# A change to a kernel

A Trainium2 kernel in raw Bass for eight cores. Each change is traced through the code before it is run; then its result is given, and at the end why.

## The inputs

The reference program's inputs, by name, type and shape, before any split over the cores:

~~~text
x: float32 [16, 128, 256]
ctx_2048: float32 [16, 128, 256]
L0_ffn_gate_w: float32 [8, 256]
L0_ffn_gate_b: float32 [8]
L0_ffn_w1: float32 [8, 512, 256]
L0_ffn_b1: float32 [8, 512]
L0_ffn_w2: float32 [8, 256, 256]
L0_ffn_b2: float32 [8, 256]
L1_xattn_Wh: float32 [2, 128, 128]
L1_xattn_wg_w: float32 [256, 256]
L1_xattn_wo_w: float32 [256, 256]
L1_xattn_gn_gamma: float32 [256]
L1_xattn_gn_beta: float32 [256]
L1_ffn_router_w: float32 [2048, 256]
L1_ffn_router_b: float32 [2048]
L1_ffn_expert_w: float32 [8, 256, 256]
L1_ffn_expert_b: float32 [8, 256]
L2_xattn_Wq: float32 [256, 256]
L2_xattn_bq: float32 [256]
L2_xattn_Wkv: float32 [256, 512]
L2_xattn_bkv: float32 [512]
L2_xattn_Wp: float32 [256, 256]
L2_xattn_bp: float32 [256]
L2_ffn_gate_w: float32 [1024, 256]
L2_ffn_gate_b: float32 [1024]
L2_ffn_val_w: float32 [1024, 256]
L2_ffn_val_b: float32 [1024]
L2_ffn_out_w: float32 [256, 1024]
L2_ffn_out_b: float32 [256]
L3_xattn_Wq: float32 [256, 2048]
L3_xattn_Wk: float32 [256, 512]
L3_xattn_Wv: float32 [256, 512]
L3_xattn_Wo: float32 [2048, 256]
L3_xattn_q_norm_w: float32 [128]
L3_xattn_k_norm_w: float32 [128]
L3_ffn_gate_w: float32 [8, 256]
L3_ffn_shared_gate_w: float32 [1, 256]
L3_ffn_shared_gate_up_w: float32 [1408, 256]
L3_ffn_shared_down_w: float32 [256, 704]
L3_ffn_w13: float32 [8, 352, 256]
L3_ffn_w2: float32 [8, 256, 176]
~~~

## The kernel

This version passes the check below. Parts that the changes do not touch are left out, as marked.

~~~python
from contextlib import ExitStack
from concourse import mybir
F32, BF16, F16, U32, F32R = mybir.dt.float32, mybir.dt.bfloat16, mybir.dt.float16, mybir.dt.uint32, mybir.dt.float32r
ALU = mybir.AluOpType
ACT = mybir.ActivationFunctionType
AX = mybir.AxisListType
CORES = 8
P = 128
BATCH, SEQ, D = 16, 128, 256
ROWS = SEQ // CORES
T = BATCH * ROWS // P
TOK = T * P
PER = P // ROWS
KB = D // P
CT = BATCH * SEQ
CTILES = CT // P
BANK = 512
EPS_LN = 1e-5
MAGIC = 1.5 * 2.0 ** 23
class Steps:
    def __init__(self, eng, sem):
        self.eng, self.sem, self.n = eng, sem, 0
    def mark(self, ins):
        self.n += 1
        return ins.then_inc(self.sem, 1)
    def wait(self):
        self.eng.wait_ge(self.sem, self.n)
def after(eng, sem, count):
    if count > 0:
        eng.wait_ge(sem, count)
def carve(arena, start, end):
    at = [start]
    def take(dims, dt=F32, rows=P):
        n = 1
        for d in dims:
            n *= d
        words = n if dt in (F32, U32, F32R) else -(-n // 2)
        v = arena[0:rows, at[0]:at[0] + words]
        at[0] += words
        assert at[0] <= end, (at[0], end)
        if dt not in (F32, F32R):
            v = v.bitcast(dt)
        if len(dims) > 1:
            names = "abcd"[:len(dims)]
            v = v.rearrange(f"p ({' '.join(names)}) -> p {' '.join(names)}", **dict(zip(names, dims)))
        return v
    take.at = at
    return take
def build(nc, d, out):
    ctx = ExitStack()
    with ctx:
        def sem(name):
            return ctx.enter_context(nc.semaphore(name))
        def sb(name, shape, dt=F32):
            return ctx.enter_context(nc.sbuf_tensor(name, shape, dt))
        x_res = sb("x_res", [P, T, D])
        xn = sb("xn", [P, T, D])
        xnT = sb("xnT", [P, KB, TOK])
# ... lines 59 to 61 left out
        ident = sb("ident", [P, P])
# ... lines 63 to 71 left out
        ps = ctx.enter_context(nc.psum_tensor("ps", [P, 8, BANK], F32))
        A_WORDS, B_WORDS, C_WORDS = 13056, 10304, 23700
        A = sb("arena_a", [P, A_WORDS])
# ... lines 75 to 85 left out
        x_done = sem("x_done")
        ln_var, ln_rstd, ln_xn = sem("ln_var"), sem("ln_rstd"), sem("ln_xn")
        ln_tr, ln_ev = sem("ln_transposed"), sem("ln_copied")
        v_own, a_own, g_own = sem("v_own"), sem("a_own"), sem("g_own")
# ... lines 90 to 95 left out
        def load(layers_done, semaphore, *pairs, order=1):
            loads.append((layers_done, order, semaphore, pairs))
            return semaphore, 16 * len(pairs)
        def x_final(eng, k):
            eng.wait_ge(*consts) if k == 0 else eng.wait_ge(x_done, k)
        def rsqrt_gpsimd(gs, to, mean_sq, scale, eps, at=0):
# ... lines 102 to 154 left out
        def l0_attention():
            PAIRS, PT = T * PER // 2, PER // 2
            PLACES = 3
# ... lines 158 to 167 left out
            SC, TR, PV = 0, 4, 7
            TURN, PRODUCT = 2, 3
            def vector(vs):
# ... lines 171 to 182 left out
                for i in range(PAIRS + PRODUCT):
                    if i < PAIRS:
                        eng.wait_ge(sc_made, i + 1)
                        s = SC + 2 * (i % 2)
                        nc.vector.tensor_reduce(nmax[:, i, :], ps[:, s:s + 2, :].rearrange("p b (m n) -> p (b m) n", n=D),
                                                axis=AX.X, op=ALU.max, negate=True).then_inc(mx, 1)
# ... lines 189 to 193 left out
                    if i < PAIRS:
# ... lines 195 to 197 left out
                        for r in range(4):
                            to = prob[:, i % PLACES, r, :]
                            last = nc.vector.tensor_scalar(to, to, rinv[:, i, r:r + 1], None, ALU.mult)
# ... lines 201 to 203 left out
            def gpsimd(gs):
# ... lines 205 to 210 left out
                halves = "p k (g e c) -> p k g e c"
# ... lines 212 to 214 left out
            def scalar(ss):
                eng = ss.eng
                for i in range(PAIRS + TURN):
                    if i < PAIRS:
                        eng.wait_ge(mx, i + 1)
                        after(eng, tr, i - PLACES + 1)
                        for r in range(4):
                            last = nc.scalar.activation(prob[:, i % PLACES, r, :],
                                                        ps[:, SC + 2 * (i % 2) + r // KB, r % KB * D:(r % KB + 1) * D], ACT.Exp,
                                                        bias=nmax[:, i, r:r + 1], accum_out=sums[:, i, r:r + 1])
# ... lines 225 to 231 left out
            def tensor(ts):
# ... lines 233 to 258 left out
                def product(i):
                    t, e, pairs = unit(i)
                    if i == 0:
                        eng.wait_ge(masked, 4)
                    eng.wait_ge(cp_v, i + 1)
                    eng.wait_ge(cp_a, i + 1)
                    for nb in range(KB):
                        for n, rows in enumerate(pairs):
                            m = nc.tensor.matmul(ps[rows, PV, t * D:(t + 1) * D], vt_eo[:, nb, e, t * P + rows.start:t * P + rows.stop], probT[:, n, nb, :],
                                                 start=e == 0 and nb == 0, stop=e == 1 and nb == KB - 1)
                    m.then_inc(pv, 1)
# ... lines 270 to 288 left out
        def experts(name, k, weights, down, take_in, take, small_after, NB, E, act_scale, biased, done, blocks_done, between,
# ... lines 290 to 294 left out
            small = [(gate, d[name + "_gate"]), (sel, d[name + "_sel"])]
            if biased:
                gate_b, ba, bb = take_in([E]), take_in([NB]), take_in([NB])
# ... lines 298 to 304 left out
            lg, top, place = take([T, E]), take([T, 8]), take([T, 8], U32)
# ... lines 306 to 311 left out
            AB, SLOTS, WE, OUT, MISC = 0, 3, 3, 4, LN_BANK
# ... lines 313 to 454 left out
            def scalar(ss):
# ... lines 456 to 472 left out
                for b in range(NB):
# ... lines 474 to 478 left out
                    nc.scalar.activation(sg[:, b % 2, :], ps[:, AB + b % SLOTS, 0:TOK], ACT.Sigmoid, scale=act_scale,
                                         bias=ba_s[:, b:b + 1] if biased else 0.0).then_inc(sig, 1)
# ... lines 481 to 486 left out
            def tensor(ts):
# ... lines 488 to 497 left out
                def products(b):
                    after(eng, ym, block(b - SLOTS + 1))
                    eng.wait_ge(rests, rests_before + w_step(b))
                    eng.wait_ge(vector_parts, vector_before + 1)
                    for n in range(2):
                        for kb in range(KB):
                            m = three(ps[:, AB + b % SLOTS, n * TOK:(n + 1) * TOK], [part[:, b % DEEP, n, kb, :] for part in (w_h, w_l)],
                                      [part[:, kb, :] for part in (x_h, x_l)], kb == 0, kb == KB - 1)
                    m.then_inc(ab, 1)
                def rows(b):
                    after(eng, ym, block(b))
                    nc.tensor.matmul(ps[:, WE, 0:TOK], sel[:, b, :], wT, start=True, stop=True).then_inc(web, 1)
                def down_(b):
# ... lines 511 to 513 left out
                    for j in range(T):
                        to = ps[:, OUT, j * D:(j + 1) * D]
# ... lines 516 to 546 left out
        def l0_ffn():
            NB = 16
# ... lines 549 to 555 left out
        def l3_ffn():
            NB = 17
# ... lines 558 to 566 left out
        def l1_attention():
            H, EPS_GN = 2, 1e-3
# ... lines 569 to 573 left out
            w_in = load(0, sem("a1_weights"), (wh, d["a1_wh"]), (whT, d["a1_whT"]), (wg, d["a1_wg"]), (wo, d["a1_wo"]),
                        (gamma, d["a1_gamma"].broadcast_to([P, D])), (beta, d["a1_beta"].broadcast_to([P, D])), order=2)
            ctx_in = load(2, sem("a1_context"), (ctx_nat, d["ctx"]))
            qT, q2T, cT = take([H, TOK]), take([H, TOK]), take([H, TOK])
# ... lines 578 to 580 left out
            GROUPS = 4
            WIDE = P // GROUPS
            DEEP = BATCH // GROUPS
            attT = take([H, WIDE])
            pick = take([ROWS])
            decay_in = load(2, sem("a1_decay"), (decay, d["a1_decay"]), (pick, d["a1_pick"]), order=0)
# ... lines 587 to 592 left out
            Q, Q2, GB, ST, OB, GT, PR = 0, 1, 2, 3, 0, 3, 1
# ... lines 594 to 598 left out
            cm, cc, cc_v = sem("a1_mixed"), sem("a1_mixed_copied"), sem("a1_mixed_copied_v")
            var_made, rstd_made = sem("a1_var"), sem("a1_rstd")
            gated_made, g_tr, g_cp, pr = sem("a1_gated"), sem("a1_gated_transposed"), sem("a1_gated_copied"), sem("a1_projected")
            def both(bank):
                return ps[:, bank, :].rearrange("p (h t) -> p h t", h=2)
            def vector(vs):
# ... lines 605 to 624 left out
                eng.wait_ge(cm, 2)
# ... lines 626 to 636 left out
                for t in range(T):
                    last = nc.vector.bn_aggr(out=gn_mv[:, t, :], in_=gn_st[:, t, :])
                last.then_inc(var_made, 1)
                eng.wait_ge(rstd_made, 1)
                for t in range(T):
# ... lines 642 to 646 left out
                    nc.vector.tensor_tensor(gated[:, t, :], nrm[:, t, :], shift[:, t, :], ALU.add).then_inc(gated_made, 1)
                for n in range(VCH, KB * VCH):
                    values_largest(vs, n)
                for t in range(T):
                    eng.wait_ge(pr, t + 1)
                    last = nc.vector.tensor_tensor(x_res[:, t, :], x_res[:, t, :], ps[:, PR + t, 0:D], ALU.add)
                last.then_inc(x_done, 1)
# ... lines 654 to 661 left out
            def scalar(ss):
# ... lines 663 to 667 left out
                nc.scalar.activation(qT, both(Q), ACT.Copy).then_inc(copied, 1)
                keys_scalar(ss, 5, True)
                eng.wait_ge(made, Q2_MADE)
                nc.scalar.activation(q2T, both(Q2), ACT.Copy).then_inc(copied, 1)
                keys_scalar(ss, 5, False)
                nc.scalar.activation(gates, both(GB), ACT.Relu).then_inc(copied, 1)
                eng.wait_ge(made, SUMS_MADE)
                nc.scalar.activation(sums_by_group, ps[:, ST, 0:H * P], ACT.Copy).then_inc(copied, 1)
# ... lines 676 to 680 left out
                eng.wait_ge(cm, 1)
                nc.scalar.activation(mixed[:, 0, :, :].rearrange("p k c -> p (k c)"), ps[:, MIXED[0], :], ACT.Copy).then_inc(cc, 1)
                for h in range(H):
                    eng.wait_ge(cm, 3 + h)
                    nc.scalar.activation(cT[:, h, :].rearrange("p (g k s) -> p g k s", g=GROUPS, k=DEEP),
                                         ps[:, TURNED_MIXED[h], :].rearrange("p (k g s) -> p g k s", k=DEEP, g=GROUPS)[:, :, :, 0:ROWS], ACT.Copy
                                         ).then_inc(cc, 1)
# ... lines 688 to 696 left out
            def tensor(ts):
# ... lines 698 to 718 left out
                for h in range(H):
                    for k in range(DEEP):
                        for g in range(GROUPS):
                            b = k * GROUPS + g
                            wide = min(WIDE, TOK - b * ROWS)
# ... lines 724 to 729 left out
                nc.tensor.matmul(ps[0:ROWS, ST, H * P:2 * H * P], pick, sums_by_group, start=True, stop=True).then_inc(sm, 1)
# ... lines 731 to 740 left out
                for h in range(H):
# ... lines 742 to 744 left out
                    m.then_inc(cm, 1)
                turn_staged(6, 1)
                for h in range(H):
                    eng.wait_ge((cc, cc_v)[h], 1)
                    for k in range(DEEP):
                        m = nc.tensor.transpose(ps[:, TURNED_MIXED[h], k * P:(k + 1) * P], mixed[:, h, k, :], ident[:])
                    m.then_inc(cm, 1)
                eng.wait_ge(cc, 1 + H)
                for t in range(T):
                    for h in range(H):
                        m = nc.tensor.matmul(ps[:, OB, t * D + h * P:t * D + (h + 1) * P], cT[:, h, t * P:(t + 1) * P], wh[:, h, :],
                                             start=True, stop=True)
                m.then_inc(om, 1)
                for t in range(T):
                    eng.wait_ge(gated_made, t + 1)
                    for kb in range(KB):
                        m = nc.tensor.transpose(ps[:, GT + t, kb * P:(kb + 1) * P], gated[:, t, kb * P:(kb + 1) * P], ident[:])
                    m.then_inc(g_tr, 1)
                    if t == 0:
                        turn_staged(7, 0)
                for t in range(T):
                    eng.wait_ge(g_cp, t + 1)
                    for kb in range(KB):
                        m = nc.tensor.matmul(ps[:, PR + t, 0:D], gatedT[:, kb, t * P:(t + 1) * P], wo[:, kb, :],
                                             start=kb == 0, stop=kb == KB - 1)
                    if t == 0:
                        m.then_inc(pr, 1)
                m.then_inc(pr, 1)
                turn_staged(7, 1)
            return tensor, scalar, vector, gpsimd
        def l1_ffn():
# ... lines 776 to 817 stand in the diff
                    nc.vector.tensor_tensor(mid2, h[:, :, 0, :], h[:, :, 1, :], ALU.min)
# ... lines 819 to 938 stand in the diff
        TINY = 1e-8
        K2 = carve(C, 0, KEEP2)
        a2_kT = K2([HPAIRS, CT], BF16)
        a2_vi = K2([CTILES, D], F16)
        a2_qT = K2([H2, TOK], BF16)
        a2_wq, a2_wkv, a2_wp = K2([KB, D]), K2([KB, 2 * D]), K2([KB, D])
        a2_bq, a2_bk, a2_bp = K2([D]), K2([D]), K2([D])
        a2_vT = C[:, 8192:8192 + KB * CT].rearrange("p (k t) -> p k t", k=KB)
        S2 = carve(C, STAGE, SCR)
        a2_a, a2_b = S2([T * H2, E2]), S2([2, T * H2, E2])
        SLOT = 64
        a2_stage = [S2([T * HPAIRS, 2, SLOT], BF16) for _ in range(2)]
        a2_parts = [s[:, :, :, 0:3 * E2].rearrange("p n q (i e) -> p n q i e", i=3) for s in a2_stage]
        a2_step, a2_rec = S2([T * H2]), S2([T * H2])
        a2_bv = S2([KB])
        a2_vmax, a2_vstep, a2_vrec = S2([KB]), S2([KB]), S2([KB])
        a2_vmaxes = S2([KB, CT // BANK])
        a2_in = load(0, sem("a2_weights"), (a2_wq, d["a2_wq"]), (a2_wkv, d["a2_wkv"]), (a2_wp, d["a2_wp"]),
                     (a2_bq, d["a2_bq"].broadcast_to([P, D])), (a2_bk, d["a2_bk"].broadcast_to([P, D])),
                     (a2_bp, d["a2_bp"].broadcast_to([P, D])), (a2_bv, d["a2_bv"]), order=0.5)
# ... lines 959 to 964 left out
        vm, vc, vq, vt_tn, vt_cp, wp_ok = (sem("a2_" + s) for s in ("values", "values_copied", "values_quantised", "values_turned",
# ... lines 966 to 972 left out
        def quantise(vs, u, bias_row, scale):
# ... lines 974 to 976 left out
            nc.vector.tensor_tensor(a2_a.rearrange("p (j h) e -> p j (h e)", j=T), ps[:, PROJ, :].rearrange("p (j c) -> p j c", c=D),
                                    bias_row.unsqueeze(1).broadcast_to([P, T, D]), ALU.add).then_inc(kread, 1)
# ... lines 979 to 998 left out
        def keys_scalar(ss, u, first):
            eng = ss.eng
            if first:
# ... lines 1002 to 1005 left out
                nc.scalar.activation(staged(u, 0), a2_b_pairs(u), ACT.Copy).then_inc(kp0, 1)
            else:
                eng.wait_ge(kr1, u + 1)
                nc.scalar.activation(staged(u, 1), a2_b_pairs(u), ACT.Copy).then_inc(kp1, 1)
# ... lines 1010 to 1017 left out
        def keys_gpsimd(gs, u, first):
            eng = gs.eng
            if first:
                eng.wait_ge(kp0, u + 1)
                nc.gpsimd.tensor_tensor(a2_b_pairs(u), a2_b_pairs(u), staged(u, 0), ALU.subtract).then_inc(kr1, 1)
            else:
                eng.wait_ge(kp1, u + 1)
                nc.gpsimd.tensor_tensor(staged(u, 2), a2_b_pairs(u), staged(u, 1), ALU.subtract).then_inc(kp2, 1)
# ... lines 1026 to 1097 left out
        VQ_WORDS = KB * CT // 2
# ... lines 1099 to 1104 left out
        def values_vector(vs):
            eng = vs.eng
            vs.mark(nc.vector.tensor_reduce(a2_vmax, a2_vmaxes, axis=AX.X, op=ALU.max))
            vs.wait()
            vs.mark(nc.vector.tensor_scalar(a2_vstep, a2_vmax, 1.0 / 127.0, TINY, ALU.mult, ALU.max))
            vs.wait()
            vs.mark(nc.vector.reciprocal(a2_vrec, a2_vstep))
            vs.wait()
            for kb in range(KB):
                vs.mark(nc.vector.tensor_scalar(a2_vT[:, kb, :], a2_vT[:, kb, :], a2_vrec[:, kb:kb + 1], MAGIC, ALU.mult, ALU.add))
                last = nc.vector.tensor_scalar(a2_wp[:, kb, :], a2_wp[:, kb, :], a2_vstep[:, kb:kb + 1], None, ALU.mult)
            last.then_inc(wp_ok, 1)
            vs.wait()
            nc.vector.tensor_scalar(a2_vq, a2_vT, MAGIC, None, ALU.subtract).then_inc(vq, 1)
        VFILL = 4
        def values_turn(n):
            nc.tensor.wait_ge(vq, 1)
            if n == 0:
                nc.tensor.wait_ge(kcp, CTILES)
                nc.tensor.wait_ge(kread, UNITS)
            after(nc.tensor, vt_cp, n - 1)
            for k in range(VFILL):
                for kb in range(KB):
                    c = n * VFILL + k
                    m = nc.tensor.transpose(banked(PROJ + n % 2, F16)[:, (k * KB + kb) * P:(k * KB + kb + 1) * P],
                                            a2_vq[:, kb, c * P:(c + 1) * P], ident_hf[:])
            m.then_inc(vt_tn, 1)
        def values_turned_scalar(ss, n):
            ss.eng.wait_ge(vt_tn, n + 1)
            nc.scalar.activation(a2_vi[:, n * VFILL:(n + 1) * VFILL, :].rearrange("p c e -> p (c e)"), banked(PROJ + n % 2, F16), ACT.Copy
                                 ).then_inc(vt_cp, 1)
        def l2_attention():
            LEVELS = 255.0
            N, HALVES, HALF, PLACES = H2 * T, 2, CT // 2, 3
# ... lines 1139 to 1144 left out
            bias, less_first, first = take([2, HALVES]), take([T, H2]), take([T, H2])
# ... lines 1146 to 1154 left out
            sm, bm, em, fm = sem("a2_scores"), sem("a2_bias"), sem("a2_exp"), sem("a2_first_factor")
# ... lines 1156 to 1160 left out
            QU = UNITS
# ... lines 1162 to 1164 left out
            def part(n, half, buffer):
# ... lines 1166 to 1187 left out
            def q_rows(q, j):
                rows = slice(q * SLOT, q * SLOT + 3 * E2)
                return (a2_qT.rearrange("p (n q) t -> p n q t", q=2)[rows, :, q, j * P:(j + 1) * P],
                        banked(TURNED, BF16).rearrange("p (n t) -> p n t", n=HPAIRS)[rows, :, :])
            def vector(vs):
# ... lines 1193 to 1204 left out
                for j in range(T):
                    eng.wait_ge(ktn, CTILES + j + 1)
                    to, src = q_rows(1, j)
                    nc.vector.tensor_copy(to, src).then_inc(qcp, 1)
                for i in range(N + 4):
# ... lines 1210 to 1214 left out
                    if i < N:
                        h, j = divmod(i, T)
                        for half, start in enumerate((START, bias[:, i % 2, 0:1])):
                            eng.wait_ge(sm, HALVES * i + half + 1)
                            after(eng, bm, HALVES * i + half)
                            nc.vector.tensor_scalar(scaled, score(i, half), nsq[:, j, h:h + 1], start, ALU.mult, ALU.min,
                                                    accum_out=bias[:, i % 2, half:half + 1]).then_inc(bm, 1)
# ... lines 1222 to 1245 left out
            def scalar(ss):
# ... lines 1247 to 1250 left out
                for q in range(2):
                    last = nc.scalar.activation(a2_parts[QU % 2][:, :, q, :, :],
# ... lines 1253 to 1255 left out
                for j in range(T):
                    eng.wait_ge(ktn, CTILES + j + 1)
                    to, src = q_rows(0, j)
                    nc.scalar.activation(to, src, ACT.Copy).then_inc(kcp, 1)
                def exps(n, half):
# ... lines 1261 to 1267 left out
                    nc.scalar.activation(part(n, half, ex), score(n, half), ACT.Exp, scale=sq[:, j, h:h + 1], bias=bias[:, n % 2, half:half + 1],
                                         accum_out=sums[:, j, h, half:half + 1]).then_inc(em, 1)
# ... lines 1270 to 1282 left out
            def tensor(ts):
# ... lines 1284 to 1313 left out
                def product(n):
                    h, j = divmod(n, T)
                    if j == 0:
                        after(eng, om, h)
                    for copies in ta:
                        eng.wait_ge(copies, n + 1)
                    c0 = j * E2
                    for c in range(CTILES):
                        v = a2_vi[:, c, h * E2:(h + 1) * E2]
                        nc.tensor.matmul(ps[:, PVB, c0:c0 + E2], nT[:, n % 2, c, :], v, start=c == 0, stop=False)
                        m = nc.tensor.matmul(ps[:, PVB, c0:c0 + E2], less, v, start=False, stop=c == CTILES - 1)
                    m.then_inc(pv, 1)
# ... lines 1326 to 1371 left out
        def l2_ffn():
# ... lines 1373 to 1385 left out
            GB, VB, HT, OUT, MISC = 3, 5, LN_BANK, 3, LN_BANK
# ... lines 1387 to 1389 left out
            def vector(vs):
# ... lines 1391 to 1401 left out
                for t in range(T):
                    last = nc.vector.tensor_scalar(x_int[:, t, :], xn[:, t, :], x_rec[:, t:t + 1], MAGIC, ALU.mult, ALU.add)
# ... lines 1404 to 1576 left out
        def weights3_rest(eng):
# ... lines 1578 to 1580 left out
            for kb in range(KB):
                last = nc.gpsimd.tensor_tensor(wv_l[kb], a3_wv[:, kb, :], wv_h[:, kb, :], ALU.subtract)
# ... lines 1583 to 1669 left out
        def l3_attention():
            H, G = H3, G3
            R = H // G
            COLS = R * ROWS
            GROUPS = BATCH // 2
# ... lines 1675 to 1677 left out
            nmax, bias, sums, rinv = (take([GROUPS, G]) for _ in range(4))
            PROBS = 3
# ... lines 1680 to 1684 left out
            sm, bm, em, pn = sem("a3_scores"), sem("a3_bias"), sem("a3_exp"), sem("a3_normed")
            tn, pc, om, oc, rm = sem("a3_turned"), sem("a3_turned_copied"), sem("a3_products"), sem("a3_products_copied"), sem("a3_result")
            QB, SS, SC, TR, PV, OUT = 3, LN_BANK, 0, 2, 4, 6
# ... lines 1688 to 1691 left out
            def vector(vs):
# ... lines 1693 to 1706 left out
                for i in range(GROUPS + 2):
# ... lines 1708 to 1715 left out
                    if i < GROUPS:
# ... lines 1717 to 1721 left out
                        nc.vector.tensor_tensor(bias[:, i, :], nmax[:, i, :], q_rs[:, :, i], ALU.mult).then_inc(bm, 1)
# ... lines 1723 to 1726 left out
                eng.wait_ge(rm, T)
                nc.vector.tensor_tensor(x_res[:], x_res[:], ps[:, OUT, :].rearrange("p (t c) -> p t c", t=T), ALU.add).then_inc(x_done, 1)
# ... lines 1729 to 1737 left out
            def scalar(ss):
# ... lines 1739 to 1743 left out
                for n in range(QP):
# ... lines 1745 to 1747 left out
                    nc.scalar.activation(qT[:, :, 2 * n:2 * n + 2, :].rearrange("p b h s -> p h b s"),
                                         ps[:, QB + n % 4, :].rearrange("p (h b s) -> p h b s", h=2, b=BATCH), ACT.Copy).then_inc(qc, 1)
                for n in range(2):
                    values3_scalar(ss, CTILES - LATE + n, LATE_BANKS[n])
                for i in range(GROUPS + 3):
                    if i == 1:
                        values3_scalar(ss, CTILES - 1, LATE_BANKS[0])
                    if i < GROUPS:
                        eng.wait_ge(bm, i + 1)
                        after(eng, tn, i - PROBS + 1)
                        for g in range(G):
                            last = nc.scalar.activation(probs[i % PROBS][:, g, :], ps[:, SC + i % 2, g * P:(g + 1) * P], ACT.Exp,
                                                        scale=q_rs[:, g, i:i + 1], bias=bias[:, i, g:g + 1], accum_out=sums[:, i, g:g + 1])
                        last.then_inc(em, 1)
                    n = i - 3
                    if n >= 0:
                        eng.wait_ge(om, n + 1)
                        nc.scalar.activation(oT[:, :, 2 * n:2 * n + 2, :].rearrange("p h b s -> p b h s"),
                                             ps[:, PV + n % 2, :].rearrange("p (b h s) -> p b h s", b=2, h=H), ACT.Copy).then_inc(oc, 1)
            def tensor(ts):
# ... lines 1768 to 1798 left out
                eng.wait_ge(k3_cp, CTILES)
# ... lines 1800 to 1813 left out
                def product(i):
                    eng.wait_ge(pc, i + 1)
                    after(eng, oc, i - 1)
                    if i == 0:
                        eng.wait_ge(v3_cp, CTILES)
                    for b in range(2):
                        for g in range(G):
                            at = b * H * ROWS + g * COLS
                            m = nc.tensor.matmul(ps[:, PV + i % 2, at:at + COLS], val[:, 2 * i + b, g * P:(g + 1) * P],
                                                 probT[:, i % 2, g * P + b * COLS:g * P + (b + 1) * COLS], start=True, stop=True)
                    m.then_inc(om, 1)
                def result(t):
# ... lines 1826 to 1829 left out
                    m.then_inc(rm, 1)
# ... lines 1831 to 1869 left out
        def _(sp):
            done = 0
            for layers_done, _, semaphore, pairs in sorted(loads, key=lambda l: l[:2]):
                if layers_done > done:
                    done = int(layers_done)
                    sp.wait_ge(x_done, done)
                if layers_done == 4.5:
                    sp.wait_ge(ktn, CTILES + T)
                if layers_done == 6.5:
                    sp.wait_ge(A3_QUERIES, 8)
                    sp.wait_ge(v3_cp, CTILES)
                for to, source in pairs:
                    sp.dma_start(to, source).then_inc(semaphore, 16)
            sp.wait_ge(x_done, len(parts))
            sp.dma_start(out, x_res[:]).then_inc(out_done, 16)
            sp.wait_ge(out_done, 16)
def kernel(**inputs):
# ... lines 1887 to 1891 left out
    def blocks(a):
        return a.reshape(a.shape[0] // P, P, a.shape[1]).transpose(1, 0, 2)
# ... lines 1894 to 1907 left out
    expert_of = np.concatenate([np.full(shared, 8), np.repeat(np.arange(8), inter)])
    expert_of = np.concatenate([expert_of, np.full(rows3 - len(expert_of), -1)])
    gate3 = padded(np.concatenate([ffn[:shared], w13[:, :inter].reshape(-1, D)]), rows3)
    up3 = padded(np.concatenate([ffn[shared:], w13[:, inter:].reshape(-1, D)]), rows3)
    down3 = padded(np.concatenate([f["L3_ffn_shared_down_w"].T, f["L3_ffn_w2"].transpose(0, 2, 1).reshape(-1, D)]), rows3)
    context = f["ctx_2048"]
    every = {
        "ctx": context.transpose(1, 0, 2),
        "ctxT": blocks(context.reshape(-1, D).T),
        "iota8": np.broadcast_to(np.arange(8, dtype=np.float32), (P, 8)),
        "even_odd": even_odd,
        "m0_gate": blocks(f["L0_ffn_gate_w"].T), "m0_gate_b": f["L0_ffn_gate_b"][None, :],
        "m0_wa": blocks(f["L0_ffn_w1"][:, 0::2].reshape(-1, D).T), "m0_wb": blocks(f["L0_ffn_w1"][:, 1::2].reshape(-1, D).T),
        "m0_ba": f["L0_ffn_b1"][:, 0::2].reshape(-1, P).T, "m0_bb": f["L0_ffn_b1"][:, 1::2].reshape(-1, P).T,
        "m0_w2": blocks(f["L0_ffn_w2"].transpose(0, 2, 1).reshape(-1, D)), "m0_b2": f["L0_ffn_b2"],
        "m0_sel": selector(8, np.repeat(np.arange(8), D)),
        "a1_wh": f["L1_xattn_Wh"].transpose(1, 0, 2), "a1_whT": f["L1_xattn_Wh"].transpose(2, 0, 1),
        "a1_wg": blocks(f["L1_xattn_wg_w"]), "a1_wo": blocks(f["L1_xattn_wo_w"]),
# ... lines 1926 to 1932 stand in the diff
        "a2_bp": f["L2_xattn_bp"][None, :],
        "f2_gate": blocks(f["L2_ffn_gate_w"].T), "f2_val": blocks(f["L2_ffn_val_w"].T), "f2_out": blocks(f["L2_ffn_out_w"].T),
        "f2_gate_b": f["L2_ffn_gate_b"][None, :], "f2_val_b": f["L2_ffn_val_b"][None, :], "f2_out_b": f["L2_ffn_out_b"][None, :],
        "a3_wq": blocks(f["L3_xattn_Wq"]), "a3_wk": blocks(f["L3_xattn_Wk"]), "a3_wv": blocks(f["L3_xattn_Wv"]),
        "a3_wo": blocks(f["L3_xattn_Wo"]), "a3_qw": f["L3_xattn_q_norm_w"][:, None], "a3_kw": f["L3_xattn_k_norm_w"][:, None],
        "m3_gate": blocks(np.concatenate([f["L3_ffn_gate_w"], f["L3_ffn_shared_gate_w"]]).T),
        "m3_wa": blocks(gate3.T), "m3_wb": blocks(up3.T), "m3_w2": blocks(down3), "m3_sel": selector(9, expert_of),
    }
    every = {f"in_{k}": np.ascontiguousarray(v) for k, v in every.items()}
    def tiles(a, c):
        return a[:, c * ROWS:(c + 1) * ROWS].reshape(T, P, D).transpose(1, 0, 2)
    maps = []
    for c in range(CORES):
        mine = {
            "x": tiles(f["x"], c), "a0_ctx": tiles(context, c),
            "a0_ctxT": blocks(context[:, c * ROWS:(c + 1) * ROWS].reshape(TOK, D).T),
            "a1_decay": decay[:, c * ROWS:(c + 1) * ROWS, :].transpose(1, 0, 2),
        }
        maps.append({**every, **{f"in_{k}": np.ascontiguousarray(v) for k, v in mine.items()}})
# ... lines 1952 to 1957 left out
    return np.concatenate(cores, axis=1)
~~~

## The check

Each version is built for the chip and then run in the instruction-level simulator with its race detector on. The run must end, and the outputs must be finite and agree with the reference within bounds. A version can fail by a data race, a semaphore race, a deadlock, NaN or inf, wrong values, a read of memory that it has not written, or a refusal by the build. The simulator fills memory that was never written with NaN and refuses most reads of bytes that still belong to an earlier tile.

## Change 1, to the kernel above

~~~diff
--- before.py
+++ after.py
@@ -776,42 +776,40 @@
             E, O = 8, D
             W = carve(B, 2080, B_WORDS)
             router, expert = W([KB, E * O]), W([KB, E * O])
-            take = carve(A, 0, A_WORDS)
-            router_b, expert_b = take([E, O]), take([O], rows=E)
-            lg = take([T, E, O])
+            take = carve(A, 0, A_WORDS - VQ_WORDS)
+            router_b, pick, expert_b = take([KB, E]), take([E, E]), take([O], rows=E)
+            lg = take([KB, E, TOK])
+            hi1, lo1 = take([4, TOK]), take([4, TOK])
+            odds = take([E, TOK])
+            products_1 = take([E, O])
             small = carve(C, SCR, C_WORDS)
-            hi1, lo1 = take([4, O]), take([4, O])
-            hi2, lo2, mid2 = small([2, O]), small([2, O]), small([2, O])
-            m1, lo3, m2, gap = small([T, O]), small([O]), small([T, O]), small([T, O])
-            p1, p2 = small([T, O]), small([T, O])
-            junk = take([2, E, O], BF16)
-            c_second, c_top, c = small([T, E]), small([T, E]), small([T, E])
-            cT = small([P], rows=E)
+            hi2, lo2, mid2 = small([2, TOK]), small([2, TOK]), small([2, TOK])
+            m1, lo3, m2, both = small([TOK]), small([TOK]), small([TOK]), small([TOK])
+            diagonal = small([E, P])
+            c, cT, part = small([T, E]), small([TOK], rows=E), small([O])
             w_in = load(2, sem("m1_weights"), (router, d["m1_router"]), (expert, d["m1_expert"]))
-            b_in = load(2, sem("m1_biases"), (router_b, d["m1_router_b"].rearrange("a (e o) -> a e o", e=E).broadcast_to([P, E, O])),
+            b_in = load(2, sem("m1_biases"), (router_b, d["m1_router_b"]), (pick, d["m1_pick"]),
                         (expert_b, d["m1_expert_b"].rearrange("a (e o) -> (a e) o", e=E)))
-            LG, EX, BI = 0, 0, 4
-            lm, lb, ba = sem("m1_logits"), sem("m1_logits_biased"), sem("m1_biases_added")
-            tm, pm, dm, cm = sem("m1_two_largest"), sem("m1_weights_of_two"), sem("m1_less_second"), sem("m1_mix")
-            ct, cc, bm, em, xa = sem("m1_mix_transposed"), sem("m1_mix_copied"), sem("m1_mixed_biases"), sem("m1_products"), sem("m1_added")
+            CB, BIAS, TURNED_C, OB = 4, 5, 6, 7
+            lm, lb = sem("m1_logits"), sem("m1_logits_biased")
+            om_, sm_, wm = sem("m1_odds"), sem("m1_sigmoids"), sem("m1_weights_made")
+            cm, cc, ct, cs = sem("m1_mix"), sem("m1_mix_copied"), sem("m1_mix_turned"), sem("m1_mix_by_token")
+            em, ec, dg = sem("m1_products"), sem("m1_products_copied"), sem("m1_diagonal")
+            rm = sem("m1_result")
             PAIRS = E // 2
             HALF = E // 2
+            ORDER = (0, 1, 4, 5, 2, 3, 6, 7)
+            def logit(ob, e):
+                return ps[:, ob * PAIRS + e // 2, e % 2 * TOK:(e % 2 + 1) * TOK]
             def vector(vs):
                 eng = vs.eng
                 ln_vector(vs, 3)
-                eng.wait_ge(*b_in)
-                def two_largest(t):
-                    for n in range(PAIRS + 1):
-                        if n < PAIRS:
-                            pair = slice(2 * n, 2 * n + 2)
-                            eng.wait_ge(lm, t * PAIRS + n + 1)
-                            nc.vector.tensor_tensor(lg[:, t, pair, :], ps[:, LG + n, :].rearrange("p (e o) -> p e o", e=2),
-                                                    router_b[:, pair, :], ALU.add).then_inc(lb, 1)
-                        if n:
-                            eng.wait_ge(lb, t * PAIRS + n)
-                            a, b = (lg[:, t, 2 * n - 2 + e, :] for e in range(2))
-                            nc.vector.tensor_tensor(hi1[:, n - 1, :], a, b, ALU.max)
-                            vs.mark(nc.vector.tensor_tensor(lo1[:, n - 1, :], a, b, ALU.min))
+                def two_largest(ob):
+                    for i in range(2):
+                        eng.wait_ge(lb, ob * E + (i + 1) * HALF)
+                        a, b = (lg[:, ob, e:e + 2, :] for e in (2 * i, HALF + 2 * i))
+                        nc.vector.tensor_tensor(hi1[:, 2 * i:2 * i + 2, :], a, b, ALU.max)
+                        vs.mark(nc.vector.tensor_tensor(lo1[:, 2 * i:2 * i + 2, :], a, b, ALU.min))
                     vs.wait()
                     h, w = (x.rearrange("p (a b) o -> p a b o", b=2) for x in (hi1, lo1))
                     nc.vector.tensor_tensor(hi2, h[:, :, 0, :], h[:, :, 1, :], ALU.max)
@@ -819,120 +817,136 @@
                     vs.mark(nc.vector.tensor_tensor(lo2, w[:, :, 0, :], w[:, :, 1, :], ALU.max))
                     vs.wait()
                     vs.mark(nc.vector.tensor_tensor(lo2, mid2, lo2, ALU.max))
-                    nc.vector.tensor_tensor(m1[:, t, :], hi2[:, 0, :], hi2[:, 1, :], ALU.max)
+                    nc.vector.tensor_tensor(m1, hi2[:, 0, :], hi2[:, 1, :], ALU.max)
                     nc.vector.tensor_tensor(lo3, hi2[:, 0, :], hi2[:, 1, :], ALU.min)
                     vs.wait()
-                    vs.mark(nc.vector.tensor_tensor(m2[:, t, :], lo2[:, 0, :], lo2[:, 1, :], ALU.max))
-                    vs.wait()
-                    nc.vector.tensor_tensor(m2[:, t, :], m2[:, t, :], lo3, ALU.max).then_inc(tm, 1)
-                    eng.wait_ge(tm, 2 * t + 1)
-                    nc.vector.tensor_tensor(gap[:, t, :], m1[:, t, :], m2[:, t, :], ALU.subtract).then_inc(tm, 1)
-                def mix(t):
-                    eng.wait_ge(pm, t + 1)
-                    for e in range(E):
-                        if e % HALF == 0:
-                            eng.wait_ge(dm, 2 * t + e // HALF + 1)
-                        nc.vector.scalar_tensor_tensor(junk[:, 0, e, :], lg[:, t, e, :], 0.0, p2[:, t, :], op0=ALU.is_equal, op1=ALU.mult,
-                                                       accum_out=c_second[:, t, e:e + 1])
-                        last = nc.vector.scalar_tensor_tensor(junk[:, 1, e, :], lg[:, t, e, :], 0.0, p1[:, t, :], op0=ALU.is_gt, op1=ALU.mult,
-                                                              accum_out=c_top[:, t, e:e + 1])
-                    vs.mark(last)
-                    vs.wait()
-                    nc.vector.tensor_tensor(c[:, t, :], c_second[:, t, :], c_top[:, t, :], ALU.add).then_inc(cm, 1)
-                    eng.wait_ge(cm, t + 1)
-                def add(t):
-                    eng.wait_ge(bm, t + 1)
-                    nc.vector.tensor_tensor(x_res[:, t, :], x_res[:, t, :], ps[:, BI, D:2 * D], ALU.add).then_inc(ba, 1)
-                    eng.wait_ge(ba, t + 1)
-                    if t == 0:
-                        eng.wait_ge(xa, PAIRS)
-                        vs.mark(nc.vector.tensor_reduce(m1[:, 0, :], lg[:, 0, :, :].rearrange("p e o -> p o e"), axis=AX.X, op=ALU.add))
+                    vs.mark(nc.vector.tensor_tensor(m2, lo2[:, 0, :], lo2[:, 1, :], ALU.max))
+                    vs.wait()
+                    vs.mark(nc.vector.tensor_tensor(m2, m2, lo3, ALU.max))
+                    vs.wait()
+                    vs.mark(nc.vector.tensor_tensor(both, m1, m2, ALU.add))
+                    vs.wait()
+                def wide(x):
+                    return x.unsqueeze(1).broadcast_to([P, HALF, TOK])
+                def weights(ob):
+                    halves = [slice(n * HALF, (n + 1) * HALF) for n in range(2)]
+                    for n in halves:
+                        nc.vector.scalar_tensor_tensor(odds[:, n, :], lg[:, ob, n, :], 2.0, wide(both), op0=ALU.mult, op1=ALU.subtract).then_inc(om_, 1)
+                    eng.wait_ge(om_, 2 * ob + 2)
+                    for n in halves:
+                        vs.mark(nc.vector.tensor_tensor(lg[:, ob, n, :], lg[:, ob, n, :], wide(m2), ALU.is_ge))
+                    vs.wait()
+                    for i, n in enumerate(halves):
+                        eng.wait_ge(sm_, 2 * ob + i + 1)
+                        nc.vector.tensor_tensor(lg[:, ob, n, :], lg[:, ob, n, :], odds[:, n, :], ALU.mult).then_inc(wm, 1)
+                values_vector(vs)
+                eng.wait_ge(*b_in)
+                two_largest(0)
+                weights(0)
+                eng.wait_ge(wm, 2)
+                two_largest(1)
+                weights(1)
+                eng.wait_ge(ct, 1)
+                nc.vector.tensor_copy(c, ps[:, TURNED_C, 0:T * E].rearrange("p (t e) -> p t e", t=T)).then_inc(cs, 1)
+                eng.wait_ge(cs, 1)
+                eng.wait_ge(em, 2 * PAIRS)
+                def product(e):
+                    return ps[:, e // 2, e % 2 * O:(e % 2 + 1) * O]
+                vs.mark(nc.vector.tensor_scalar(part, product(0), c[:, 0, 0:1], None, ALU.mult))
+                eng.wait_ge(ct, 2)
+                vs.mark(nc.vector.tensor_tensor(x_res[:, 0, :], x_res[:, 0, :], ps[:, BIAS, 0:O], ALU.add))
+                vs.wait()
+                for e in range(1, E):
+                    to = part if e % 2 == 0 else x_res[:, 0, :]
+                    vs.mark(nc.vector.scalar_tensor_tensor(to, product(e), c[:, 0, e:e + 1], to, op0=ALU.mult, op1=ALU.add))
+                    if e % 2 == 0 or e == E - 1:
                         vs.wait()
-                        vs.mark(nc.vector.tensor_tensor(x_res[:, 0, :], x_res[:, 0, :], m1[:, 0, :], ALU.add))
-                        return
-                    for n in range(PAIRS):
-                        vs.wait()
-                        eng.wait_ge(em, t * PAIRS + n + 1)
-                        for e in range(2):
-                            i = nc.vector.scalar_tensor_tensor(x_res[:, t, :], ps[:, EX + n % PAIRS, e * O:(e + 1) * O],
-                                                               c[:, t, 2 * n + e:2 * n + e + 1], x_res[:, t, :], op0=ALU.mult, op1=ALU.add)
-                            if e == 0:
-                                vs.mark(i)
-                                vs.wait()
-                        i.then_inc(xa, 1)
-                        eng.wait_ge(xa, t * PAIRS + n + 1)
-                values_vector(vs)
-                two_largest(0)
-                two_largest(1)
-                mix(0)
-                mix(1)
-                add(0)
-                add(1)
-                eng.sem_inc(x_done, 1)
+                vs.mark(nc.vector.tensor_tensor(x_res[:, 0, :], x_res[:, 0, :], part, ALU.add))
+                eng.wait_ge(rm, 1)
+                vs.wait()
+                nc.vector.tensor_tensor(x_res[:, 1, :], x_res[:, 1, :], ps[:, OB, 0:O], ALU.add).then_inc(x_done, 1)
             def gpsimd(gs):
-                eng = gs.eng
                 ln_gpsimd(gs, 3)
-                eng.wait_ge(*b_in)
-                for t in range(T):
-                    eng.wait_ge(tm, 2 * t + 1)
-                    for half in range(2):
-                        l = lg[:, t, half * HALF:(half + 1) * HALF, :]
-                        nc.gpsimd.tensor_tensor(l, l, m2[:, t, :].unsqueeze(1).broadcast_to([P, HALF, O]), ALU.subtract).then_inc(dm, 1)
             def scalar(ss):
                 eng = ss.eng
                 ln_scalar(eng, 3)
-                for t in range(T):
-                    if t:
-                        for n in range(CTILES // VFILL):
-                            values_turned_scalar(ss, n)
-                    eng.wait_ge(tm, 2 * t + 2)
-                    nc.scalar.activation(p1[:, t, :], gap[:, t, :], ACT.Sigmoid)
-                    nc.scalar.activation(p2[:, t, :], gap[:, t, :], ACT.Sigmoid, scale=-1.0).then_inc(pm, 1)
-                for t in range(T):
-                    eng.wait_ge(ct, t + 1)
-                    after(eng, bm, t)
-                    nc.scalar.activation(cT, ps[0:E, BI, 0:P], ACT.Copy).then_inc(cc, 1)
-                    if t == 0:
-                        for n in range(PAIRS):
-                            eng.wait_ge(em, n + 1)
-                            for e in range(2):
-                                last = nc.scalar.activation(lg[:, 0, 2 * n + e, :], ps[:, EX + n, e * O:(e + 1) * O], ACT.Copy,
-                                                            scale=c[:, 0, 2 * n + e:2 * n + e + 1])
-                            last.then_inc(xa, 1)
+                eng.wait_ge(*b_in)
+                for ob in range(KB):
+                    for n, e in enumerate(ORDER):
+                        if n % 2 == 0:
+                            eng.wait_ge(lm, ob * PAIRS + n // 2 + 1)
+                        nc.scalar.activation(lg[:, ob, e, :], logit(ob, e), ACT.Identity, bias=router_b[:, ob, e:e + 1]).then_inc(lb, 1)
+                def sigmoids(ob):
+                    for n in range(2):
+                        eng.wait_ge(om_, 2 * ob + n + 1)
+                        half = odds[:, n * HALF:(n + 1) * HALF, :].rearrange("p e t -> p (e t)")
+                        nc.scalar.activation(half, half, ACT.Sigmoid).then_inc(sm_, 1)
+                def products_copied(n):
+                    eng.wait_ge(em, n + 1)
+                    nc.scalar.activation(products_1[:, 2 * n:2 * n + 2, :].rearrange("p e o -> p (e o)"), ps[:, n, :], ACT.Copy).then_inc(ec, 1)
+                sigmoids(0)
+                for n in range(PAIRS):
+                    products_copied(n)
+                for n in range(CTILES // VFILL):
+                    values_turned_scalar(ss, n)
+                sigmoids(1)
+                eng.wait_ge(cm, 1)
+                nc.scalar.activation(cT, ps[0:E, CB, 0:TOK], ACT.Copy).then_inc(cc, 1)
+                eng.wait_ge(cs, 1)
+                for e in range(E):
+                    last = nc.scalar.activation(diagonal[:, e, :], ident[:], ACT.Copy, scale=c[:, 1, e:e + 1])
+                    if e % HALF == HALF - 1:
+                        last.then_inc(dg, 1)
             def tensor(ts):
                 eng = ts.eng
                 eng.wait_ge(vc, KB * VCH)
                 ln_tensor(eng, 3)
                 eng.wait_ge(*w_in)
-                eng.wait_ge(*b_in)
                 xnT_ready(eng, 3)
-                def products(n):
-                    t, pair = divmod(n, PAIRS)
-                    after(eng, lb, T * PAIRS - PAIRS + n % PAIRS + 1)
-                    after(eng, xa, n - PAIRS + 1)
+                for ob in range(KB):
+                    for n, e in enumerate(ORDER):
+                        for kb in range(KB):
+                            m = nc.tensor.matmul(logit(ob, e), router[:, kb, e * O + ob * P:e * O + (ob + 1) * P], xnT[:, kb, :],
+                                                 start=kb == 0, stop=kb == KB - 1)
+                        if n % 2:
+                            m.then_inc(lm, 1)
+                def products(t, n):
+                    if t:
+                        eng.wait_ge(lb, E)
+                    else:
+                        eng.wait_ge(ec, n + 1)
                     for kb in range(KB):
-                        m = nc.tensor.matmul(ps[:, EX + n % PAIRS, :], xnT[:, kb, t * P:(t + 1) * P], expert[:, kb, pair * BANK:(pair + 1) * BANK],
+                        m = nc.tensor.matmul(ps[:, n, :], xnT[:, kb, t * P:(t + 1) * P], expert[:, kb, n * BANK:(n + 1) * BANK],
                                              start=kb == 0, stop=kb == KB - 1)
                     m.then_inc(em, 1)
+                for n in range(PAIRS):
+                    products(1, n)
+                eng.wait_ge(lb, KB * E)
+                values_turn(0)
+                values_turn(1)
+                for n in range(PAIRS):
+                    products(0, n)
+                for n in range(2, CTILES // VFILL):
+                    values_turn(n)
+                for ob in range(KB):
+                    for e in range(E):
+                        eng.wait_ge(wm, 2 * ob + e // HALF + 1)
+                        m = nc.tensor.matmul(ps[0:E, CB, 0:TOK], pick[:, e, :], lg[:, ob, e, :], start=ob == 0 and e == 0,
+                                             stop=ob == KB - 1 and e == E - 1)
+                m.then_inc(cm, 1)
+                eng.wait_ge(cc, 1)
+                eng.wait_ge(vt_cp, CTILES // VFILL)
                 for t in range(T):
-                    for n in range(PAIRS):
-                        after(eng, lb, (t - 1) * PAIRS + n + 1)
-                        for kb in range(KB):
-                            m = nc.tensor.matmul(ps[:, LG + n, :], xnT[:, kb, t * P:(t + 1) * P], router[:, kb, n * BANK:(n + 1) * BANK],
-                                                 start=kb == 0, stop=kb == KB - 1)
-                        m.then_inc(lm, 1)
-                for n in range(PAIRS):
-                    products(n)
-                for n in range(CTILES // VFILL):
-                    values_turn(n)
+                    m = nc.tensor.transpose(ps[:, TURNED_C, t * E:(t + 1) * E], cT[:, t * P:(t + 1) * P], ident[0:E, 0:E])
+                m.then_inc(ct, 1)
                 for t in range(T):
-                    eng.wait_ge(cm, t + 1)
-                    after(eng, ba, t)
-                    nc.tensor.transpose(ps[0:E, BI, 0:P], c[:, t, :], ident[:]).then_inc(ct, 1)
-                    eng.wait_ge(cc, t + 1)
-                    nc.tensor.matmul(ps[:, BI, D:2 * D], cT, expert_b, start=True, stop=True).then_inc(bm, 1)
-                    for n in (PAIRS,) if t == 0 else range(PAIRS + 1, T * PAIRS):
-                        products(n)
+                    m = nc.tensor.matmul(ps[:, (BIAS, OB)[t], 0:O], cT[:, t * P:(t + 1) * P], expert_b, start=True, stop=t == 0)
+                    if t == 0:
+                        m.then_inc(ct, 1)
+                for e in range(E):
+                    eng.wait_ge(dg, e // HALF + 1)
+                    m = nc.tensor.matmul(ps[:, OB, 0:O], diagonal[:, e, :], products_1[:, e, :], start=False, stop=e == E - 1)
+                m.then_inc(rm, 1)
             return tensor, scalar, vector, gpsimd
         H2, E2 = 16, 16
         HPAIRS = H2 // 2
@@ -1926,7 +1940,8 @@
         "a1_pick": np.concatenate([np.eye(P // 4, ROWS, dtype=np.float32)] * 4),
         "a1_gamma": f["L1_xattn_gn_gamma"][None, :], "a1_beta": f["L1_xattn_gn_beta"][None, :],
         "m1_router": blocks(f["L1_ffn_router_w"].reshape(D, 8, D).transpose(2, 1, 0).reshape(D, -1)),
-        "m1_router_b": f["L1_ffn_router_b"].reshape(D, 8).T.reshape(1, -1),
+        "m1_router_b": blocks(f["L1_ffn_router_b"].reshape(D, 8)),
+        "m1_pick": np.broadcast_to(np.eye(8, dtype=np.float32).reshape(1, 8, 8), (P, 8, 8)),
         "m1_expert": blocks(f["L1_ffn_expert_w"].reshape(-1, D).T), "m1_expert_b": f["L1_ffn_expert_b"].reshape(1, -1),
         "a2_wq": blocks(f["L2_xattn_Wq"]), "a2_wkv": blocks(f["L2_xattn_Wkv"]), "a2_wp": blocks(f["L2_xattn_Wp"]),
         "a2_bq": f["L2_xattn_bq"][None, :], "a2_bk": f["L2_xattn_bkv"][None, :D], "a2_bv": f["L2_xattn_bkv"][D:].reshape(KB, P).T,
~~~

### Trace

1. Hunks in the diff's order.
 - Storage: arena A gets `router_b`, `pick`, `expert_b`, `lg` [KB,E,TOK], `hi1`/`lo1`, `odds` and `products_1`. C from `SCR` gets the tournament tiles, `both`, `diagonal`, `c`, `cT` and `part`.
 - Loads: `b_in` now brings `m1_router_b`, `m1_pick` and the expert bias.
 - Banks and semaphores: CB 4, BIAS 5, TURNED_C 6, OB 7; thirteen semaphores in place of twelve; `ORDER` and `logit`.
 - `vector`: `two_largest`, `weights`, and a sum over experts for tile 0; `x_done` rides on the last add.
 - `gpsimd`: the subtraction and its `b_in` wait go.
 - `scalar`: biased logits, sigmoids, product copies, value turns, `cT` and diagonals.
 - `tensor`: transposed logits, products, turns, mix, transposes, biases and diagonal products.
 - Host: `m1_router_b` is blocked by output channel; `m1_pick` is new.

2. Space. T = 2, TOK = 256, KB = 2, E = 8. A in words: 16+64+256 = 336; `lg` 4096 gives 4432; `hi1`,`lo1` 2048 give 6480; `odds` 2048 gives 8528; `products_1` 2048 gives 10576. The limit is 13056−2048 = 11008, so 432 words (1728 bytes) remain. `small`: 1536+1024+1024+16+256+256 = 4112 words, against the old 4528. B is unchanged: 2080+8192 = 10272 of 10304. Everything fits.

3. Does `b_in`, sent at `x_done` 2, land on live data of `l1_attention`? The old transfer filled A words 0 to 2304; the new one fills 0 to 336, a subset. The rest of A is written only after the layer norm of this part. The old tiles ended at 2304+4096+2048+2048 = 10496, so 80 words are newly used. Their earlier owners are not printed, but they are first written after the products of this layer. The storage statement uses `VQ_WORDS`, assigned further down in `build`, inside the body of `l1_ffn`; that body already uses `VFILL` in the same way. The call site is left out.

4. Layout. `m1_router` is (d, e, o), so columns `e * O + ob * P` give expert e, block ob. The stationary operand is [128,128], the moving one [128,256], and the output [128 channels, 256 tokens]. The host bias `blocks(reshape(D, 8))` is [P, KB, 8], so `router_b[:, ob, e:e + 1]` is the bias of that channel. `pick[:, e, :]` is 128 rows of unit vector e, so the mix puts the channel sum in row e.

5. Logit handshakes. For ob=0 the banks are 0,0,2,2,1,1,3,3; for ob=1 they are 4,4,6,6,5,5,7,7. `lm` rises after each pair and ACT waits `ob * PAIRS + n // 2 + 1`: 1 for the first pair, 5 at ob=1 first, 8 last. PE is never in the bank ACT reads. The second expert's `start` clears bits of the whole bank; by the Trainium skill's page on PSUM it leaves data alone, and the first expert's group is finished. `lb` 4 means experts 0,1,4,5, which is just what `for e in (2 * i, HALF + 2 * i)` reads at i=0; `lb` 8 completes 2,3,6,7. For ob=1 the values are 12 and 16.

6. Tournament and weights. The unmarked `hi2`, `mid2`, `m1` and `lo3` precede a marked instruction on the FIFO vector queue, and the next `vs.wait()` covers them. `m2` is marked and waited twice, then `both`. Odds are 2l − (m1+m2): m1−m2 for the top and m2−m1 for the second, so the sigmoid gives the old p1 and p2. The mask `is_ge` m2 is exact, because m2 is a copied value of `lg`.
 Is `lg` overwritten while the odds read it? `eng.wait_ge(om_, 2 * ob + 2)` stands before the mask. Are `odds`, `both` and `m2` rewritten early for ob=1? `eng.wait_ge(wm, 2)` closes it, since all multiplies have then ended. Sigmoids work in place after `om_`, and the multiply waits `sm_` 1,2 then 3,4.

7. Products. `products(1, n)` overwrites banks 0 to 3 after `lb` 8, when ACT has read all ob=0 logits. ACT copies bank n after `em` n+1. `products(0, n)` waits `ec` n+1 before reusing bank n. DVE reads them only after `em` 8. `products_1` therefore holds tile 1 and the banks hold tile 0, matching `c[:, 1]` in `diagonal` and `c[:, 0]` in `product(e)`.

8. Can the queues lock? PE: logits, four products, `lb` 16, turns 0 and 1, products 0, turns 2 and 3, mix. ACT: 16 logits, sigmoids(0), four copies, four turned copies, sigmoids(1), `cm`. Turn 0 needs `vq`, which DVE issues before everything else here. `products(0, 0)` needs `ec` 1, behind sigmoids(0), which needs `om_` 2 from DVE, which needs only `lb` 8. Turn 2 waits `vt_cp` 1 and turn 3 waits 2; ACT reaches them after `ec` 4. DVE next needs `sm_` 4, which follows `vt_cp` 4, reachable without DVE. Then `cm`, `cc`, `ct`, `cs`, `dg` and `rm` form a chain without a back edge.

9. Banks 4 to 7 now take logits before the waits `kcp` and `kread` inside `values_turn(0)`. Can they hit a bank where background keys are still being read? `PROJ`, `TURNED`, `LN_BANK` and the last copies in `l1_attention` are left out. Both engines' queues in this part start with `ln_vector` or `ln_scalar`, so any such copy is queued in the previous part, ahead of this layer norm. The Trainium skill's page on PSUM calls the ScalarE and VectorE queues strict FIFO. PE also waits `vc` and `xnT_ready` before the first logit, and `kread` precedes the last `x_done` on DVE. Which engine signals each piece is not visible, so a residual risk stays, without a printed fault.

10. Do the turned values clash? Turn 0 is behind `lb` 16, so all logits in 4 to 7 have been read. CB is 4, written before the `vt_cp` wait; the old bank BI=4 was likewise written with no `vt_cp` wait while ACT's turned copies could be pending. That gives evidence that 4 is outside `PROJ`, though the number is unprinted. Banks 5, 6 and 7 are written after `eng.wait_ge(vt_cp, CTILES // VFILL)`, which is 4.

11. Mix and accumulation. The 16 `pick` matmuls use `start` only at the first, with nothing else in bank 4. Each waits `wm` 1,2,3,4 in order. `pick` and `expert_b` have no direct PE wait, but DVE waited `b_in` before any `wm`, so the order carries through. `cT` [8,256] is copied after `cm`, and PE waits `cc`. Two transposes fill columns 0–8 and 8–16 of bank 6; the second clears bits only. OB: the bias matmul starts the group, and eight diagonal matmuls add with `start=False` on the same [128,256]. `dg` 1 covers e 0–3 and 2 covers 4–7.

12. Tile 0 sum. `part` = e0, `x_res` += bias, both waited. e=1 goes to `x_res`, e=2 to `part`, then a wait; e=3 and 4, wait; e=5 and 6, wait; e=7, wait. Each accumulator's previous write is waited on before its next use. DVE reads bank 6 at `ct` 1 while PE writes 5 and 7; it reads 5 at `ct` 2. After `rm` and `vs.wait()` the tile 1 add raises `x_done` once, with tile 0 already complete.

13. Operand legality. Each `scalar_tensor_tensor` and `tensor_tensor` has at most one PSUM input. SBUF inputs all start at partition 0. GpSimd touches no PSUM. PSUM outputs are fp32 and at most 256 columns.

14. Weighing. No certain fault appears. The riskiest new access is the ob=1 logits in banks 4 to 7 ahead of the `kcp` wait; `xnT_ready(eng, 3)` with the FIFO queues of ACT and DVE is the line that most plausibly closes it. A pass is forecast, with a bank race as the main alternative.

Verdict before the run: it passes the check (chance of passing: 81 in 100).

### Result

The version passed the check. It also gave the right result on a Trainium2 chip.

## Why change 1 passed

A near version failed with a data race:

~~~text
RaceCondition: Single-core race (core 0)
READ(x_res) without proper synchronization with prior op WRITE(x_res) which is DVE instruction #299, but this READ is only synchronized with DVE instructions through #298.
Prior Instruction I-5730 : DVE TensorTensor wait:S[m1_result]>=1 out=[dt.float32@x_res_set+256:[[512, 128], [1, 256]]] in=[dt.float32@x_res_set+256:[[512, 128], [1, 256]], dt.float32@ps_set+3584:[[4096, 128], [1, 256]]] op=AluOpType.add 
Current Instruction I-5736 : DVE BNStats out=[dt.float32@bn_st_set+6:[[12, 128], [1, 6]]] in=[dt.float32@x_res_set+256:[[512, 128], [1, 256]]]  update:S[v_own]++1
~~~

From that version to this one:

~~~diff
--- before.py
+++ after.py
@@ -864,7 +864,6 @@
                 vs.mark(nc.vector.tensor_tensor(x_res[:, 0, :], x_res[:, 0, :], part, ALU.add))
                 eng.wait_ge(rm, 1)
-                nc.vector.tensor_tensor(x_res[:, 1, :], x_res[:, 1, :], ps[:, OB, 0:O], ALU.add)
-                vs.wait()
-                eng.sem_inc(x_done, 1)
+                vs.wait()
+                nc.vector.tensor_tensor(x_res[:, 1, :], x_res[:, 1, :], ps[:, OB, 0:O], ALU.add).then_inc(x_done, 1)
             def gpsimd(gs):
                 ln_gpsimd(gs, 3)
~~~

The weak place is the end of `vector` in `l1_ffn`. The last write of `x_res[:, 1, :]` must be complete before the next layer norm reads it on the same engine. Here the add itself carries `.then_inc(x_done, 1)`, so `x_done` rises only when the add has finished. The `vs.wait()` before it covers the marked `part` add that closes tile 0, so one count stands for both tiles.

In the near version the add had no increment. The `vs.wait()` behind it waited only for the marked count, which the add had not raised, and `eng.sem_inc(x_done, 1)` was not tied to the completion of the add. The message shows this: the `TensorTensor` I-5730 waits `m1_result` and prints no update, and `BNStats` I-5736 reads `x_res_set+256`, synchronised only through instruction #298 while the write is #299.

The rule comes from the message, and the Trainium skill's VectorE page agrees: order on the queue does not make a read after a write safe, and the per-op DRAIN is no visibility fence. The reader's own wait is in left-out lines; `x_final` waits `x_done`, so it is likely the wait that uses the count.

The trace in hindsight. The forecast was right. Step 12 decided it: it put the single `x_done` on the tile 1 add, after `vs.wait()`, though it did not say why a separate increment would fail. Step 14 ranked another place, the logits in banks 4 to 7, as the riskiest access.

Step 13 is false at "PSUM outputs are fp32 and at most 256 columns". `products` writes `ps[:, n, :]`, which is `BANK` = 512 fp32 columns, and `values_turn` transposes into `banked(PROJ + n % 2, F16)`. The 512 columns still fill just one bank, and the form of `values_turn` is not changed by the diff, so the slip did not affect the forecast.

Step 6 is loose about `m1` and `lo3`. The `vs.wait()` right behind them counts only the marked `lo2` before them; the wait after the marked `m2` is the one that covers them, and it stands before their first reads.

Steps 9 and 10 rested on left-out lines for `PROJ`, `kread` and `LN_BANK`; step 3 did so for the earlier owners of A. The result settles those doubts for the simulator, and the chip run gave the right values.

To carry over: when the last write of a buffer on VectorE is announced by a semaphore, check that the increment sits on that write or on a later compute instruction of VectorE, or that a wait covering that write, or an explicit drain, stands before a separate `sem_inc`; a wait on an older marked count does not cover it, even for a reader on the same engine.
